# A change to a kernel

A Trainium2 kernel in raw Bass. Each change is traced through the code before it is run; then its result is given, and at the end why.

## The inputs

The reference program's inputs, by name, type and shape:

~~~text
L0_attn_x: float32 [4, 512, 128]
L0_attn_norm_w: float32 [2, 128]
L0_attn_in_proj_w: float32 [2, 512, 128]
L0_attn_conv_w: float32 [2, 256, 4]
L0_attn_conv_b: float32 [2, 256]
L0_attn_x_proj_w: float32 [2, 40, 256]
L0_attn_dt_w: float32 [2, 256, 8]
L0_attn_dt_b: float32 [2, 256]
L0_attn_A_log: float32 [2, 256, 16]
L0_attn_Dp: float32 [2, 256]
L0_attn_out_w: float32 [2, 128, 256]
L0_ffn_Wr: float32 [128, 8]
L0_ffn_br: float32 [8]
L0_ffn_W1: float32 [8, 128, 512]
L0_ffn_b1: float32 [8, 512]
L0_ffn_W2: float32 [8, 512, 128]
L0_ffn_b2: float32 [8, 128]
~~~

## The kernel

This version passes the check below. Parts that the changes do not touch are left out, as marked.

~~~python
from contextlib import ExitStack
import concourse.bass as bass
import numpy as np
from concourse import mybir
F32 = mybir.dt.float32
ALU = mybir.AluOpType
ACT = mybir.ActivationFunctionType
AX = mybir.AxisListType
TABLES = "natural_log_exp_and_others"
D = 128
NB = 4
L = 512
E = 8
F = 512
FT = F // 128
S1 = E * FT
TT = L // 128
EI = 256
ET = EI // 128
NS = 16
R = 8
KC = 4
NL = 2
CH = 64
NC = L // CH
UN = NC * ET
CW = NS * CH
HC = NC // 2
BETA = 0.6
EPS = 1e-5
ITERS = 25
SMALL = 1.0 / 32
XW = 32 + 2 * NS
PACK_IN = [("in_w", 2 * EI), ("xp", ET * XW), ("conv_w", ET * KC), ("conv_b", ET), ("dt_b", ET),
           ("a_log", ET * NS), ("norm_w", 1), ("dt_w", EI)]
PACK_OUT = [("out_w", ET * D), ("dp", ET)]
def columns(pack):
    at, col = 0, {}
    for name, n in pack:
        col[name] = at
        at += n
    return col, at
COL_IN, NW_IN = columns(PACK_IN)
COL_OUT, NW_OUT = columns(PACK_OUT)
class Ffn:
    def __init__(self, nc, x, src, out, dram, consts, tag):
        self.nc, self.x, self.src, self.out, self.dram, self.tag = nc, x, src, out, dram, tag
        self.consts = consts
    def build(self):
        nc, x, tag = self.nc, self.x, self.tag
        with ExitStack() as ctx:
            def sb(name, shape):
                return ctx.enter_context(nc.sbuf_tensor(f"{name}_{tag}", shape, F32))
            def sem(name):
                return ctx.enter_context(nc.semaphore(f"{name}_{tag}"))
            ps = ctx.enter_context(nc.psum_tensor(f"ps_{tag}", [128, 8, 512], F32))
            ps_hidden = [ps[:, 0, :], ps[:, 1, :]]
            ps_y = [ps[:, 2, :], ps[:, 3, :]]
            ps_gate = ps[:, 4, :]
            ps_logit = ps[:, 7, 0:NB * TT * E]
            ps_gT = ps[0:E, 5, :]
            w1 = sb("w1", [D, S1, 128])
            w2 = sb("w2", [128, S1, D])
            b1 = sb("b1", [128, S1])
            b2 = sb("b2", [D, E])
            wr = sb("wr", [D, E])
            br = sb("br", [128, E])
            ones = sb("ones", [128, 128])
            ident = sb("ident", [128, 128])
            sel = sb("sel", [E, E, 128])
            eps = sb("eps", [128, 1])
            xn = sb("xn", [D, NB, L])
            hidden = sb("hidden", [128, 4, L])
            yb = sb("yb", [D, E, L])
            prod = sb("prod", [D, L])
            acc = sb("acc", [D, L])
            G = NB * TT
# ... lines 78 to 80 left out
            gates = sb("gates", [128, G, E])
            mask = sb("mask", [128, G, E])
# ... lines 83 to 89 left out
            gT = sb("gT", [E, NB * L])
            s_x = sem("x_loaded")
            s_c = sem("constants_loaded")
            s_w1 = [sem(f"w1_{e}_loaded") for e in range(E)]
            s_w2 = [sem(f"w2_{e}_loaded") for e in range(E)]
# ... lines 95 to 98 left out
            s_lnv = sem("log_variance_ready")
            s_rs = sem("rstd_ready")
            s_xn = sem("normed_ready")
            s_log = sem("logits_ready")
            s_dve = sem("gating_step_done")
            s_exp = sem("gating_log_done")
            s_gates = sem("gates_ready")
            s_gt = sem("gates_transposed")
            s_gtc = sem("gates_copied")
            s_gb = sem("gate_broadcast")
            s_mm1 = sem("hidden_product_ready")
            s_h = sem("hidden_ready")
            s_mm2 = sem("hidden_used")
            s_y = sem("expert_output_ready")
# ... lines 113 to 115 left out
            s_out = sem("x_stored")
            s_passed = sem("wait_passed")
            LAG = 2
            with nc.Block() as block:
                @block.sync
                def _(sp):
                    if self.src is not None:
                        sp.dma_start(x[:, :, :], self.src).then_inc(s_x, 16)
                    for t, name in ((b1, "b1"), (b2, "b2"), (wr, "wr"), (ones, "ones"), (ident, "ident"), (sel, "sel"), (br, "br")):
                        src = self.dram[name]
                        sp.dma_start(t[tuple([slice(None)] * len(t.shape))], src).then_inc(s_c, 16)
                    for e in range(E):
                        sp.dma_start(w1[:, e * FT:(e + 1) * FT, :], self.dram["w1"][:, e * FT:(e + 1) * FT, :]).then_inc(s_w1[e], 16)
                        sp.dma_start(w2[:, e * FT:(e + 1) * FT, :], self.dram["w2"][:, e * FT:(e + 1) * FT, :]).then_inc(s_w2[e], 16)
                    if self.out is not None:
                        for c in range(NB):
                            sp.wait_ge(s_new, c + 1)
                            sp.dma_start(self.out[:, c, :], x[:, c, :]).then_inc(s_out, 16)
                        sp.wait_ge(s_out, 16 * NB)
                @block.tensor
                def _(pe):
                    if self.src is not None:
                        pe.wait_ge(s_x, 16)
                    pe.wait_ge(s_c, 16 * 7)
                    for c in range(NB):
                        pe.matmul(ps[:, c, :], ones[:, :], x[:, c, :], start=True, stop=True).then_inc(s_mean, 1)
                    for c in range(NB):
                        pe.wait_ge(s_sq, c + 1)
                        pe.matmul(ps[:, NB + c, :], ones[:, :], hidden[:, c, :], start=True, stop=True).then_inc(s_var, 1)
                    pe.wait_ge(s_xn, NB)
                    for t in range(NB * TT):
                        mm = pe.matmul(ps_logit[:, t * E:(t + 1) * E], xn[:, t // TT, (t % TT) * 128:(t % TT + 1) * 128], wr[:, :],
                                       start=True, stop=True)
                    mm.then_inc(s_log, 1)
                    def hidden_product(c, s):
                        if isinstance(c, int) and c == 0 and s % FT == 0:
                            pe.wait_ge(s_w1[s // FT], 16)
                        if not (isinstance(c, int) and c == 0 and s < 2):
                            pe.wait_ge(s_h, c * S1 + s - 1)
                        pe.matmul(ps_hidden[s % 2], w1[:, s, :], xn[:, bass.ds(c, 1), :], start=True, stop=True).then_inc(s_mm1, 1)
                    def expert_product(c, s):
                        e, f = s // FT, s % FT
                        if isinstance(c, int) and c == 0 and f == 0:
                            pe.wait_ge(s_w2[e], 16)
                        if f == 0 and not (isinstance(c, int) and c == 0 and e < 2):
                            pe.wait_ge(s_y, c * E + e - 1)
                        pe.wait_ge(s_h, c * S1 + s + 1)
                        mm = pe.matmul(ps_y[e % 2], w2[:, s, :], hidden[:, s % 4, :], start=(f == 0), stop=(f == FT - 1))
                        mm.then_inc(s_mm2, 1)
                    def gate_broadcast(c, e):
                        pe.wait_ge(s_prod, c * E + e + 1)
                        pe.sem_inc(s_passed, 1)
                        pe.matmul(ps_gate, sel[:, e, :], gT[:, bass.ds(c * L, L)], start=True, stop=True).then_inc(s_gb, 1)
                    def batch(c, gates_of):
                        for s in range(S1 + LAG):
                            if s < S1:
                                if gates_of is not None and s % FT == 0:
                                    gate_broadcast(gates_of, s // FT)
                                hidden_product(c, s)
                            if s >= LAG:
                                expert_product(c, s - LAG)
                    batch(0, None)
                    pe.wait_ge(s_gates, 1)
                    for c in range(NB):
                        if c:
                            pe.wait_ge(s_gtc, c)
                        for t in range(TT):
                            mm = pe.transpose(ps_gT[:, t * 128:(t + 1) * 128], gates[:, c * TT + t, :], ident[:, :])
                        mm.then_inc(s_gt, 1)
                    pe.wait_ge(s_gtc, NB)
                    with pe.Fori(1, NB) as c:
                        batch(c, c - 1)
                    for e in range(E):
                        gate_broadcast(NB - 1, e)
                @block.scalar
                def _(act):
                    act.preload_act_table_set(TABLES)
                    act.wait_ge(s_c, 16 * 7)
                    for c in range(NB):
                        act.wait_ge(s_xc, c + 1)
                        act.activation(hidden[:, c, :], yb[:, c, :], ACT.Square).then_inc(s_sq, 1)
                    for c in range(NB):
                        act.wait_ge(s_var, c + 1)
                        act.activation(yb[:, NB + c, :], ps[:, NB + c, :], ACT.Ln, bias=eps[:, 0:1]).then_inc(s_lnv, 1)
                    for c in range(NB):
                        act.wait_ge(s_lnv, c + 1)
                        act.activation(yb[:, NB + c, :], yb[:, NB + c, :], ACT.Exp, scale=-0.5).then_inc(s_rs, 1)
                    def relu(c, s):
                        act.wait_ge(s_mm1, c * S1 + s + 1)
                        if not (isinstance(c, int) and c == 0 and s < 4):
                            act.wait_ge(s_mm2, c * S1 + s - 3)
                        act.activation(hidden[:, s % 4, :], ps_hidden[s % 2], ACT.Relu, bias=b1[:, s:s + 1]).then_inc(s_h, 1)
                    def expert_out(c, e):
                        act.wait_ge(s_mm2, c * S1 + (e + 1) * FT)
                        if not (isinstance(c, int) and c == 0):
                            act.wait_ge(s_prod, (c - 1) * E + e + 2)
                        act.activation(yb[:, e, :], ps_y[e % 2], ACT.Identity, bias=b2[:, e:e + 1]).then_inc(s_y, 1)
                    def batch(c):
                        for s in range(S1 + LAG + 1):
                            if s < S1:
                                relu(c, s)
                            if s > LAG and (s - LAG - 1) % FT == FT - 1:
                                expert_out(c, (s - LAG - 1) // FT)
                    batch(0)
                    with act.Fori(1, NB) as c:
                        batch(c)
                @block.vector
                def _(dve):
                    dve.sem_inc(s_prod, 1)
                    dve.memset(eps[:, :], EPS).then_inc(s_dve, 1)
                    for c in range(NB):
                        dve.wait_ge(s_mean, c + 1)
                        dve.tensor_tensor(yb[:, c, :], x[:, c, :], ps[:, c, :], ALU.subtract).then_inc(s_xc, 1)
                    for c in range(NB):
                        dve.wait_ge(s_xc, c + 1)
                        dve.wait_ge(s_rs, c + 1)
                        dve.tensor_tensor(xn[:, c, :], yb[:, c, :], yb[:, NB + c, :], ALU.mult).then_inc(s_xn, 1)
                    done = [1]
                    def then(ins):
                        done[0] += 1
                        ins.then_inc(s_dve, 1)
                        dve.wait_ge(s_dve, done[0])
                    def wide(t):
                        return t[:, :].unsqueeze(2).broadcast_to([128, G, E])
# ... lines 240 to 244 left out
                    dve.wait_ge(s_c, 16 * 7)
# ... lines 246 to 263 left out
                    then(dve.tensor_tensor(z[:, :, :], z2[:, :, :], wide(step), ALU.mult))
                    dve.scalar_tensor_tensor(gates[:, :, :], z[:, :, :], 1e-9, z[:, :, :], ALU.is_gt, ALU.mult).then_inc(s_gates, 1)
                    for c in range(NB):
                        dve.wait_ge(s_gt, c + 1)
                        dve.tensor_copy(gT[:, c * L:(c + 1) * L], ps_gT).then_inc(s_gtc, 1)
                    def combine(c):
                        for e in range(E):
                            dve.wait_ge(s_gb, c * E + e + 1)
                            dve.wait_ge(s_y, c * E + e + 1)
                            if e == 0:
                                if not isinstance(c, int):
                                    dve.wait_ge(s_new, c)
                                dve.tensor_tensor(acc[:, :], yb[:, e, :], ps_gate, ALU.mult).then_inc(s_prod, 1)
                                continue
                            if e > 1:
                                dve.wait_ge(s_acc, c * (E - 1) + e - 1)
                            dve.tensor_tensor(prod[:, :], yb[:, e, :], ps_gate, ALU.mult).then_inc(s_prod, 1)
                            dve.wait_ge(s_prod, c * E + e + 2)
                            dve.tensor_tensor(acc[:, :], acc[:, :], prod[:, :], ALU.add).then_inc(s_acc, 1)
                        dve.wait_ge(s_acc, (c + 1) * (E - 1))
                        dve.scalar_tensor_tensor(x[:, bass.ds(c, 1), :], acc[:, :].unsqueeze(1), 0.5, x[:, bass.ds(c, 1), :], ALU.mult, ALU.add)\
                           .then_inc(s_new, 1)
                    combine(0)
                    with dve.Fori(1, NB) as c:
                        combine(c)
class Mamba:
    def __init__(self, nc, x, dram):
        self.nc, self.x, self.dram = nc, x, dram
    def build(self):
        nc, x, dram = self.nc, self.x, self.dram
        PAIRS = NL * NB
        with ExitStack() as ctx:
            def sb(name, shape):
                return ctx.enter_context(nc.sbuf_tensor(name, shape, F32))
            def sem(name):
                return ctx.enter_context(nc.semaphore(name))
            ps = ctx.enter_context(nc.psum_tensor("ps_m", [128, 8, 512], F32))
# ... lines 301 to 396 left out
            s_end = sem("m_x_updated")
            s_passed = {name: sem(f"m_wait_passed_{name}") for name in ("pe", "pool", "sp", "dve")}
            def wi(name, k=0, n=1, rows=128):
                at = COL_IN[name] + k
                return w_in[0:rows, at:at + n]
            def wo(p, name, k=0, n=1):
                at = COL_OUT[name] + k
                return w_out[p][:, at:at + n]
            def is0(i):
                return isinstance(i, int) and i == 0
# ... lines 407 to 418 left out
            with nc.Block() as block:
# ... lines 420 to 433 left out
                            sp.sem_inc(s_passed["sp"], 1)
# ... lines 435 to 438 left out
                            sp.sem_inc(s_passed["sp"], 1)
# ... lines 440 to 442 left out
                        sp.sem_inc(s_passed["sp"], 1)
# ... lines 444 to 449 left out
                        sp.sem_inc(s_passed["sp"], 1)
# ... lines 451 to 707 left out
                def _(pool):
                    def kernel_of(i, p, c):
                        if c == 0:
                            pool.wait_ge(s_xpc, i * 3 + 3)
                        if not (is0(i) and c < 2):
                            pool.wait_ge(s_v, (i * NC + c - 1) * ET)
                        if c > 1:
                            pool.wait_ge(s_ca, i * (NC - 1) + c - 1)
                        elif c == 0 and not is0(i):
                            pool.wait_ge(s_ca, i * (NC - 1))
                        pool.tensor_tensor(g[c % 2][0:CH, :, :], kern[:, :].unsqueeze(1).broadcast_to([CH, NS, CH]),
                                           bt[p][:, c, :].unsqueeze(2).broadcast_to([CH, NS, CH]), ALU.mult).then_inc(s_g, 1)
                    def first_decays(i, half):
                        pool.wait_ge(s_da, (i * 2 + half + 1) * ET * NS)
                        pool.sem_inc(s_passed["pool"], 1)
                        d0 = decay[:, half, :, :, :, 0].rearrange("p e c n -> p (e c n)")
                        pool.tensor_copy(decay0[:, half, :, :, :].rearrange("p e c n -> p (e c n)"), d0).then_inc(s_d0c, 1)
                        pool.wait_ge(s_d0c, i * 2 + half + 1)
                        pool.sem_inc(s_passed["pool"], 1)
                        pool.memset(d0, 0.0).then_inc(s_d0, 1)
                    def times_c(i, c, et):
                        if et == 0:
                            pool.wait_ge(s_cb[c], i * 16 + 16)
                        pool.wait_ge(s_scan, (i * NC + c) * ET + et + 1)
                        if not (is0(i) and c < 2):
                            pool.wait_ge(s_y, (i * NC + c - 2) * ET + et + 1)
                        pool.tensor_tensor(hc[(c % 2) * ET + et][:, :, :], h[et][:, :, :], cb[:, c, :, :], ALU.mult).then_inc(s_hc, 1)
                    def prologue():
                        pool.memset(zeros, 0.0).then_inc(s_init, 1)
                        pool.wait_ge(s_init, 1)
                        for et in range(ET):
                            pool.memset(cv[et][:, 0:KC - 1], 0.0).then_inc(s_init, 1)
                        pool.wait_ge(s_c, 16 * 5)
                        kernel_of(0, 0, 0)
                        first_decays(0, 0)
                    def slot(i, p, c, et, prev, more):
                        if et == 0:
                            if c < NC - 1:
                                kernel_of(i, p, c + 1)
                            elif more:
                                kernel_of(i + 1, 1 - p, 0)
                        if c * ET + et == 7:
                            first_decays(i, 1)
                        times_c(i, c, et)
                        if et == 0 and c == NC - 1 and more:
                            first_decays(i + 1, 0)
                    pairs(pool, prologue, slot, lambda: None)
                @block.vector
                def _(dve):
# ... lines 757 to 782 left out
                    def softplus(i, p, et):
                        n = (i * ET + et) * 6
                        dve.wait_ge(s_ex, i * ET + et + 1)
                        dve.tensor_scalar(sig[et][:, :], ex[:, :], SMALL, None, ALU.is_lt).then_inc(s_sd, 1)
                        dve.tensor_scalar(mag[:, :], ex[:, :], -1.0 / 4, 1.0 / 3, ALU.mult, ALU.add).then_inc(s_sd, 1)
                        dve.wait_ge(s_sd, n + 2)
                        dve.tensor_tensor(mag[:, :], mag[:, :], ex[:, :], ALU.mult).then_inc(s_sd, 1)
                        dve.wait_ge(s_sd, n + 3)
                        dve.scalar_tensor_tensor(mag[:, :], mag[:, :], -0.5, ex[:, :], ALU.add, ALU.mult).then_inc(s_sd, 1)
                        dve.wait_ge(s_sd, n + 4)
                        dve.scalar_tensor_tensor(mag[:, :], mag[:, :], 1.0, ex[:, :], ALU.add, ALU.mult).then_inc(s_sd, 1)
                        dve.wait_ge(s_sd, n + 5)
                        dve.wait_ge(s_sp, (i * ET + et) * 2 + 1)
                        dve.sem_inc(s_passed["dve"], 1)
                        dve.copy_predicated(lg[:, :], sig[et][:, :].bitcast(mybir.dt.uint32), mag[:, :]).then_inc(s_sd, 1)
                        dve.wait_ge(s_sd, n + 6)
                        dve.wait_ge(s_sp, (i * ET + et) * 2 + 2)
                        if et == 0 and not is0(i):
                            dve.wait_ge(s_da, i * 2 * ET * NS)
                        dve.tensor_tensor(delta[:, et, :], lin[et][:, :], lg[:, :], ALU.add).then_inc(s_delta, 1)
                        dve.wait_ge(s_delta, i * ET + et + 1)
                        dve.tensor_tensor(u[p][:, et, :], delta[:, et, :], xb[p][:, et, :], ALU.mult).then_inc(s_u, 1)
                    def reduce_states(i, c, et):
                        dve.wait_ge(s_hc, (i * NC + c) * ET + et + 1)
                        dve.tensor_reduce(y[:, et, c * CH:(c + 1) * CH], hc[(c % 2) * ET + et][:, :, :].rearrange("p n t -> p t n"),
                                          AX.X, ALU.add).then_inc(s_y, 1)
                    def gated_output(i, p, et):
                        dve.wait_ge(s_y, (i * NC + NC - 1) * ET + et + 1)
                        dve.wait_ge(s_wo[p], (i // 2) * 16 + 16 if isinstance(i, int) else (i >> 1) * 16 + 16)
                        dve.scalar_tensor_tensor(xb[p][:, et, :], xb[p][:, et, :], wo(p, "dp", et), y[:, et, :], ALU.mult, ALU.add)\
                           .then_inc(s_yd, 1)
                        dve.wait_ge(s_yd, i * ET + et + 1)
                        dve.tensor_tensor(sz[p][:, et, :], xb[p][:, et, :], sz[p][:, et, :], ALU.mult).then_inc(s_yg, 1)
                    def residual(i):
                        dve.wait_ge(s_op, i + 1)
                        at = bass.ds(i & (NB - 1), 1)
                        dve.tensor_tensor(a[:, at, :], a[:, at, :], bank_a.unsqueeze(1), ALU.add).then_inc(s_res, 1)
                    def prologue():
                        dve.memset(eps[:, :], EPS).then_inc(s_eps, 1)
                        for c in range(NB):
                            dve.wait_ge(s_mean, c + 1)
                            dve.tensor_tensor(ln_x(c), x[:, c, :], ps[:, c, :], ALU.subtract).then_inc(s_lnx, 1)
                        for c in range(NB):
                            dve.wait_ge(s_lnx, c + 1)
                            dve.wait_ge(s_lnrs, c + 1)
                            dve.tensor_tensor(a[:, c, :], ln_x(c), ln_rs(c), ALU.mult).then_inc(s_a, 1)
                        dve.wait_ge(s_a, NB)
                        normed(0)
# ... lines 831 to 838 left out
                    def slot(i, p, c, et, prev, more):
# ... lines 840 to 844 left out
                        if c:
                            t = i * (NC - 1) * ET * 2 + ((c - 1) * ET + et) * 2
                            dve.wait_ge(s_scan, un - 1)
                            dve.tensor_tensor(carry_in[:, :], decay0[:, half, et, ch, :], h[et][:, :, CH - 1], ALU.mult).then_inc(s_t0, 1)
                            reduce_states(i, c - 1, et)
                            dve.wait_ge(s_t0, t + 1)
                            dve.wait_ge(s_v, un + 1)
                            dve.tensor_tensor(ps_v[et][:, :, 0], ps_v[et][:, :, 0], carry_in[:, :], ALU.add).then_inc(s_t0, 1)
                            dve.wait_ge(s_t0, t + 2)
                        elif prev:
# ... lines 855 to 858 left out
                        dve.tensor_tensor_scan(h[et][:, :, :].rearrange("p n t -> p (n t)"),
                                               decay[:, half, et, ch, :, :].rearrange("p n t -> p (n t)"),
                                               ps_v[et].rearrange("p n t -> p (n t)"), 0.0, ALU.mult, ALU.add).then_inc(s_scan, 1)
                        if prev and k == 1:
                            for e2 in range(ET):
# ... lines 864 to 879 left out
                    def epilogue():
# ... lines 881 to 885 left out
                        dve.wait_ge(s_res, PAIRS)
                        dve.tensor_tensor(x[:, :, :], x[:, :, :], a[:, :, :], ALU.add).then_inc(s_end, 1)
                        dve.wait_ge(s_end, 1)
                    pairs(dve, prologue, slot, epilogue)
def macaron(nc, dram):
    with ExitStack() as ctx:
        x = ctx.enter_context(nc.sbuf_tensor("x_res", [D, NB, L], F32))
        Ffn(nc, x, dram["x"], None, dram, None, "f1").build()
        Mamba(nc, x, dram).build()
        Ffn(nc, x, None, dram["out"], dram, None, "f2").build()
def kernel(**inputs):
# ... lines 897 to 909 left out
    def tiles(v):
        return v.reshape(NL, ET, 128, -1).transpose(0, 2, 1, 3).reshape(NL, 128, -1)
# ... lines 912 to 914 left out
    parts = {
        "in_w": f["m_in_proj_w"].transpose(0, 2, 1),
        "xp": tiles(np.concatenate([xp[:, :, :R], np.zeros((NL, EI, 32 - R), np.float32), xp[:, :, R + NS:], xp[:, :, R:R + NS]], axis=2)),
        "out_w": tiles(f["m_out_w"].transpose(0, 2, 1)),
        "conv_w": tiles(f["m_conv_w"]),
        "conv_b": tiles(f["m_conv_b"]),
# ... lines 921 to 936 left out
    dram = {n: nc.dram_tensor(f"in_{n}", v.shape, F32, kind="ExternalInput").ap() for n, v in arrays.items()}
    dram["out"] = nc.dram_tensor("out_x", (D, NB, L), F32, kind="ExternalOutput").ap()
    dram["c_scratch"] = nc.dram_tensor("c_scratch", (NC, NS, CH), F32, kind="Internal").ap()
# ... lines 940 to 943 left out
~~~

## The check

Each version is built for the chip and then run in the instruction-level simulator with its race detector on. The run must end, and the outputs must be finite and agree with the reference within bounds. A version can fail by a data race, a semaphore race, a deadlock, NaN or inf, wrong values, a read of memory that it has not written, or a refusal by the build. The simulator fills memory that was never written with NaN and refuses most reads of bytes that still belong to an earlier tile.

## Change 1, to the kernel above

~~~diff
--- before.py
+++ after.py
@@ -3,6 +3,7 @@
 import numpy as np
 from concourse import mybir
 F32 = mybir.dt.float32
+F32R = mybir.dt.float32r
 ALU = mybir.AluOpType
 ACT = mybir.ActivationFunctionType
 AX = mybir.AxisListType
@@ -43,24 +44,30 @@
 COL_IN, NW_IN = columns(PACK_IN)
 COL_OUT, NW_OUT = columns(PACK_OUT)
 class Ffn:
-    def __init__(self, nc, x, src, out, dram, consts, tag):
+    def __init__(self, nc, x, src, out, dram, tag):
         self.nc, self.x, self.src, self.out, self.dram, self.tag = nc, x, src, out, dram, tag
-        self.consts = consts
     def build(self):
-        nc, x, tag = self.nc, self.x, self.tag
+        nc, x, tag, dram = self.nc, self.x, self.tag, self.dram
+        LAG = 3
+        RING = 4
+        G = NB * TT
+        HALF = S1 // 2
+        VEC = range(HALF + 1, S1 - LAG - 1, 2)
+        AHEAD = 2 * E
         with ExitStack() as ctx:
-            def sb(name, shape):
-                return ctx.enter_context(nc.sbuf_tensor(f"{name}_{tag}", shape, F32))
+            def sb(name, shape, dtype=F32):
+                return ctx.enter_context(nc.sbuf_tensor(f"{name}_{tag}", shape, dtype))
             def sem(name):
                 return ctx.enter_context(nc.semaphore(f"{name}_{tag}"))
             ps = ctx.enter_context(nc.psum_tensor(f"ps_{tag}", [128, 8, 512], F32))
             ps_hidden = [ps[:, 0, :], ps[:, 1, :]]
             ps_y = [ps[:, 2, :], ps[:, 3, :]]
-            ps_gate = ps[:, 4, :]
-            ps_logit = ps[:, 7, 0:NB * TT * E]
-            ps_gT = ps[0:E, 5, :]
-            w1 = sb("w1", [D, S1, 128])
-            w2 = sb("w2", [128, S1, D])
+            ps_gate = [ps[:, 4, :], ps[:, 5, :]]
+            ps_logit = ps[:, 7, 0:G * E]
+            ps_gT = ps[0:E, 7, :]
+            w = [sb("w1", [D, S1, 128]), sb("w2", [128, S1, D])]
+            wh = [sb(f"w{m + 1}_high", [128, S1, 128], F32R) for m in range(2)]
+            wl = [sb(f"w{m + 1}_low", [128, S1, 128], F32R) for m in range(2)]
             b1 = sb("b1", [128, S1])
             b2 = sb("b2", [D, E])
             wr = sb("wr", [D, E])
@@ -68,18 +75,21 @@
             ones = sb("ones", [128, 128])
             ident = sb("ident", [128, 128])
             sel = sb("sel", [E, E, 128])
+            selr = sb("sel_r", [E, E, 128], F32R)
             eps = sb("eps", [128, 1])
             xn = sb("xn", [D, NB, L])
-            hidden = sb("hidden", [128, 4, L])
-            yb = sb("yb", [D, E, L])
-            prod = sb("prod", [D, L])
+            xh = sb("xn_high", [D, NB, L], F32R)
+            xl = sb("xn_low", [D, NB, L], F32R)
+            hf = sb("hidden", [128, RING, L])
+            hh = sb("hidden_high", [128, RING, L], F32R)
+            hl = sb("hidden_low", [128, RING, L], F32R)
+            yb = sb("yb", [D, 2 * E, L])
+            prod = sb("prod", [D, 2, L])
             acc = sb("acc", [D, L])
-            G = NB * TT
             xs = sb("xs", [128, G, E])
             z = sb("z", [128, G, E])
             z2 = sb("z2", [128, G, E])
             gates = sb("gates", [128, G, E])
-            mask = sb("mask", [128, G, E])
             mx = sb("mx", [128, G])
             lo = sb("lo", [128, G])
             dm = sb("dm", [128, G])
@@ -87,153 +97,254 @@
             f_lo = sb("f_lo", [128, G])
             f_m = sb("f_m", [128, G])
             step = sb("step", [128, G])
-            gT = sb("gT", [E, NB * L])
-            s_x = sem("x_loaded")
+            g_tok = sb("gates_of_batch", [128, TT, E])
+            gh = sb("gates_high", [E, L], F32R)
+            gl = sb("gates_low", [E, L], F32R)
+            s_x = [sem(f"x{c}_loaded") for c in range(NB)] if self.src is not None else None
+            s_ones = sem("ones_loaded")
             s_c = sem("constants_loaded")
-            s_w1 = [sem(f"w1_{e}_loaded") for e in range(E)]
-            s_w2 = [sem(f"w2_{e}_loaded") for e in range(E)]
+            s_w = [sem(f"w_{e}_loaded") for e in range(E)]
             s_mean = sem("mean_ready")
             s_xc = sem("centred_ready")
             s_sq = sem("squares_ready")
             s_var = sem("variance_ready")
-            s_lnv = sem("log_variance_ready")
-            s_rs = sem("rstd_ready")
+            s_rs = sem("rstd_step")
             s_xn = sem("normed_ready")
+            s_part = sem("part_split")
+            s_ws = sem("weights_split")
+            s_xsp = sem("normed_split")
+            s_sel = sem("selectors_ready")
+            s_eps = sem("eps_filled")
             s_log = sem("logits_ready")
             s_dve = sem("gating_step_done")
-            s_exp = sem("gating_log_done")
             s_gates = sem("gates_ready")
+            s_gtok = sem("gates_of_batch_ready")
             s_gt = sem("gates_transposed")
+            s_gth = sem("gates_high_copied")
             s_gtc = sem("gates_copied")
             s_gb = sem("gate_broadcast")
             s_mm1 = sem("hidden_product_ready")
-            s_h = sem("hidden_ready")
+            s_hf = sem("hidden_ready")
+            s_hlp = sem("hidden_low_by_pool_ready")
+            s_hld = sem("hidden_low_by_vector_ready")
             s_mm2 = sem("hidden_used")
-            s_y = sem("expert_output_ready")
+            s_y = sem("expert_output_copied")
             s_prod = sem("gated_output_ready")
             s_acc = sem("gated_sum_ready")
             s_new = sem("x_updated")
-            s_out = sem("x_stored")
-            s_passed = sem("wait_passed")
-            LAG = 2
+            s_out = sem("x_stored") if self.out is not None else None
+            s_passed = sem("wait_passed_pe")
+            def is0(c):
+                return isinstance(c, int) and c == 0
+            def low_wait(eng, c, s):
+                mine = S1 - len(VEC)
+                if is0(c):
+                    eng.wait_ge(s_hlp, s + 1)
+                elif s > VEC[-1]:
+                    eng.wait_ge(s_hlp, c * mine + s + 1)
+                elif s in VEC:
+                    eng.wait_ge(s_hld, (c - 1) * len(VEC) + VEC.index(s) + 1)
+                else:
+                    eng.wait_ge(s_hlp, (c - 1) * mine + S1 + s + 1 - sum(v < s for v in VEC))
+            def low_part(eng, c, s, ready):
+                eng.wait_ge(s_hf, (c * S1 + s + 1) * 2)
+                if not (is0(c) and s < RING):
+                    eng.wait_ge(s_mm2, c * S1 + s + 1 - RING)
+                eng.tensor_tensor(hl[:, s % RING, :], hf[:, s % RING, :], hh[:, s % RING, :].bitcast(F32), ALU.subtract)\
+                   .then_inc(ready, 1)
+            OWN_GATES = E + 2
+            def own_step(e):
+                return max(OWN_GATES + 2 + e, e * FT + FT + LAG + 2)
             with nc.Block() as block:
                 @block.sync
                 def _(sp):
+                    sp.dma_start(ones[:, :], dram["ones"]).then_inc(s_ones, 16)
                     if self.src is not None:
-                        sp.dma_start(x[:, :, :], self.src).then_inc(s_x, 16)
-                    for t, name in ((b1, "b1"), (b2, "b2"), (wr, "wr"), (ones, "ones"), (ident, "ident"), (sel, "sel"), (br, "br")):
-                        src = self.dram[name]
-                        sp.dma_start(t[tuple([slice(None)] * len(t.shape))], src).then_inc(s_c, 16)
+                        for c in range(NB):
+                            sp.dma_start(x[:, c, :], self.src[:, c, :]).then_inc(s_x[c], 16)
+                    for t, name in ((wr, "wr"), (br, "br"), (sel, "sel"), (b1, "b1"), (b2, "b2"), (ident, "ident")):
+                        sp.dma_start(t[tuple([slice(None)] * len(t.shape))], dram[name]).then_inc(s_c, 16)
                     for e in range(E):
-                        sp.dma_start(w1[:, e * FT:(e + 1) * FT, :], self.dram["w1"][:, e * FT:(e + 1) * FT, :]).then_inc(s_w1[e], 16)
-                        sp.dma_start(w2[:, e * FT:(e + 1) * FT, :], self.dram["w2"][:, e * FT:(e + 1) * FT, :]).then_inc(s_w2[e], 16)
+                        for m in range(2):
+                            sp.dma_start(w[m][:, e * FT:(e + 1) * FT, :], dram[f"w{m + 1}"][:, e * FT:(e + 1) * FT, :]).then_inc(s_w[e], 16)
                     if self.out is not None:
                         for c in range(NB):
-                            sp.wait_ge(s_new, c + 1)
+                            sp.wait_ge(s_new, c + 2)
                             sp.dma_start(self.out[:, c, :], x[:, c, :]).then_inc(s_out, 16)
                         sp.wait_ge(s_out, 16 * NB)
                 @block.tensor
                 def _(pe):
-                    if self.src is not None:
-                        pe.wait_ge(s_x, 16)
-                    pe.wait_ge(s_c, 16 * 7)
+                    pe.wait_ge(s_ones, 16)
                     for c in range(NB):
+                        if self.src is not None:
+                            pe.wait_ge(s_x[c], 16)
                         pe.matmul(ps[:, c, :], ones[:, :], x[:, c, :], start=True, stop=True).then_inc(s_mean, 1)
                     for c in range(NB):
                         pe.wait_ge(s_sq, c + 1)
-                        pe.matmul(ps[:, NB + c, :], ones[:, :], hidden[:, c, :], start=True, stop=True).then_inc(s_var, 1)
+                        pe.matmul(ps[:, NB + c, :], ones[:, :], hf[:, c, :], start=True, stop=True).then_inc(s_var, 1)
                     pe.wait_ge(s_xn, NB)
-                    for t in range(NB * TT):
+                    pe.wait_ge(s_c, 16 * 6)
+                    for t in range(G):
                         mm = pe.matmul(ps_logit[:, t * E:(t + 1) * E], xn[:, t // TT, (t % TT) * 128:(t % TT + 1) * 128], wr[:, :],
                                        start=True, stop=True)
                     mm.then_inc(s_log, 1)
                     def hidden_product(c, s):
-                        if isinstance(c, int) and c == 0 and s % FT == 0:
-                            pe.wait_ge(s_w1[s // FT], 16)
-                        if not (isinstance(c, int) and c == 0 and s < 2):
-                            pe.wait_ge(s_h, c * S1 + s - 1)
-                        pe.matmul(ps_hidden[s % 2], w1[:, s, :], xn[:, bass.ds(c, 1), :], start=True, stop=True).then_inc(s_mm1, 1)
+                        if is0(c) and s % FT == 0:
+                            pe.wait_ge(s_ws, s // FT + 1)
+                        if is0(c) and s == 0:
+                            pe.wait_ge(s_xsp, 1)
+                        if not (is0(c) and s < 2):
+                            pe.wait_ge(s_hf, (c * S1 + s - 1) * 2)
+                            pe.sem_inc(s_passed, 1)
+                        at = bass.ds(c, 1)
+                        pe.matmul(ps_hidden[s % 2], wh[0][:, s, :], xh[:, at, :], start=True, stop=False)
+                        pe.matmul(ps_hidden[s % 2], wh[0][:, s, :], xl[:, at, :], start=False, stop=False)
+                        pe.matmul(ps_hidden[s % 2], wl[0][:, s, :], xh[:, at, :], start=False, stop=True).then_inc(s_mm1, 1)
                     def expert_product(c, s):
                         e, f = s // FT, s % FT
-                        if isinstance(c, int) and c == 0 and f == 0:
-                            pe.wait_ge(s_w2[e], 16)
-                        if f == 0 and not (isinstance(c, int) and c == 0 and e < 2):
+                        if f == 0 and not (is0(c) and e < 2):
                             pe.wait_ge(s_y, c * E + e - 1)
-                        pe.wait_ge(s_h, c * S1 + s + 1)
-                        mm = pe.matmul(ps_y[e % 2], w2[:, s, :], hidden[:, s % 4, :], start=(f == 0), stop=(f == FT - 1))
-                        mm.then_inc(s_mm2, 1)
+                        low_wait(pe, c, s)
+                        pe.matmul(ps_y[e % 2], wh[1][:, s, :], hh[:, s % RING, :], start=(f == 0), stop=False)
+                        pe.matmul(ps_y[e % 2], wl[1][:, s, :], hh[:, s % RING, :], start=False, stop=False)
+                        pe.matmul(ps_y[e % 2], wh[1][:, s, :], hl[:, s % RING, :], start=False, stop=(f == FT - 1)).then_inc(s_mm2, 1)
+                    def gate_transposes(c):
+                        pe.wait_ge(s_gtok, c + 1)
+                        pe.sem_inc(s_passed, 1)
+                        for t in range(TT):
+                            mm = pe.transpose(ps_gT[:, t * 128:(t + 1) * 128], g_tok[:, t, :], ident[:, :])
+                        mm.then_inc(s_gt, 1)
                     def gate_broadcast(c, e):
-                        pe.wait_ge(s_prod, c * E + e + 1)
+                        if e == 0:
+                            pe.wait_ge(s_gtc, c + 1)
+                        pe.wait_ge(s_prod, AHEAD + c * E + e - 1)
                         pe.sem_inc(s_passed, 1)
-                        pe.matmul(ps_gate, sel[:, e, :], gT[:, bass.ds(c * L, L)], start=True, stop=True).then_inc(s_gb, 1)
-                    def batch(c, gates_of):
-                        for s in range(S1 + LAG):
-                            if s < S1:
-                                if gates_of is not None and s % FT == 0:
-                                    gate_broadcast(gates_of, s // FT)
-                                hidden_product(c, s)
-                            if s >= LAG:
-                                expert_product(c, s - LAG)
-                    batch(0, None)
-                    pe.wait_ge(s_gates, 1)
-                    for c in range(NB):
-                        if c:
-                            pe.wait_ge(s_gtc, c)
-                        for t in range(TT):
-                            mm = pe.transpose(ps_gT[:, t * 128:(t + 1) * 128], gates[:, c * TT + t, :], ident[:, :])
-                        mm.then_inc(s_gt, 1)
-                    pe.wait_ge(s_gtc, NB)
-                    with pe.Fori(1, NB) as c:
-                        batch(c, c - 1)
-                    for e in range(E):
-                        gate_broadcast(NB - 1, e)
+                        pe.matmul(ps_gate[e % 2], selr[:, e, :], gh[:, :], start=True, stop=False)
+                        pe.matmul(ps_gate[e % 2], selr[:, e, :], gl[:, :], start=False, stop=True).then_inc(s_gb, 1)
+                    def products(c, s):
+                        hidden_product(c, s)
+                        if s >= LAG:
+                            expert_product(c, s - LAG)
+                        elif not is0(c):
+                            expert_product(c - 1, S1 + s - LAG)
+                    for s in range(S1):
+                        products(0, s)
+                    pe.wait_ge(s_xsp, NB)
+                    with pe.Fori(1, NB - 1) as c:
+                        for s in range(S1):
+                            if s == HALF - 2:
+                                gate_transposes(c - 1)
+                            products(c, s)
+                            if s >= HALF and s % 2 == 0:
+                                gate_broadcast(c - 1, (s - HALF) // 2)
+                    gate_transposes(NB - 2)
+                    for s in range(S1):
+                        products(NB - 1, s)
+                        if 1 <= s <= E:
+                            gate_broadcast(NB - 2, s - 1)
+                        if s == OWN_GATES:
+                            gate_transposes(NB - 1)
+                        for e in range(E - 1):
+                            if s == own_step(e) - 1:
+                                gate_broadcast(NB - 1, e)
+                    for s in range(S1 - LAG, S1):
+                        expert_product(NB - 1, s)
+                    gate_broadcast(NB - 1, E - 1)
                 @block.scalar
                 def _(act):
                     act.preload_act_table_set(TABLES)
-                    act.wait_ge(s_c, 16 * 7)
+                    act.wait_ge(s_eps, 1)
                     for c in range(NB):
                         act.wait_ge(s_xc, c + 1)
-                        act.activation(hidden[:, c, :], yb[:, c, :], ACT.Square).then_inc(s_sq, 1)
+                        act.activation(hf[:, c, :], yb[:, c, :], ACT.Square).then_inc(s_sq, 1)
                     for c in range(NB):
                         act.wait_ge(s_var, c + 1)
-                        act.activation(yb[:, NB + c, :], ps[:, NB + c, :], ACT.Ln, bias=eps[:, 0:1]).then_inc(s_lnv, 1)
+                        act.activation(yb[:, NB + c, :], ps[:, NB + c, :], ACT.Ln, bias=eps[:, 0:1]).then_inc(s_rs, 1)
                     for c in range(NB):
-                        act.wait_ge(s_lnv, c + 1)
+                        act.wait_ge(s_rs, c + 1)
                         act.activation(yb[:, NB + c, :], yb[:, NB + c, :], ACT.Exp, scale=-0.5).then_inc(s_rs, 1)
                     def relu(c, s):
                         act.wait_ge(s_mm1, c * S1 + s + 1)
-                        if not (isinstance(c, int) and c == 0 and s < 4):
-                            act.wait_ge(s_mm2, c * S1 + s - 3)
-                        act.activation(hidden[:, s % 4, :], ps_hidden[s % 2], ACT.Relu, bias=b1[:, s:s + 1]).then_inc(s_h, 1)
+                        if not (is0(c) and s < RING):
+                            act.wait_ge(s_mm2, c * S1 + s + 1 - RING)
+                        act.activation(hf[:, s % RING, :], ps_hidden[s % 2], ACT.Relu, bias=b1[:, s:s + 1]).then_inc(s_hf, 1)
+                        act.activation(hh[:, s % RING, :], ps_hidden[s % 2], ACT.Relu, bias=b1[:, s:s + 1]).then_inc(s_hf, 1)
                     def expert_out(c, e):
                         act.wait_ge(s_mm2, c * S1 + (e + 1) * FT)
-                        if not (isinstance(c, int) and c == 0):
-                            act.wait_ge(s_prod, (c - 1) * E + e + 2)
-                        act.activation(yb[:, e, :], ps_y[e % 2], ACT.Identity, bias=b2[:, e:e + 1]).then_inc(s_y, 1)
+                        if not is0(c):
+                            act.wait_ge(s_prod, AHEAD + (c - 2) * E + e + 1)
+                        act.activation(yb[:, bass.ds((c & 1) * E + e, 1), :], ps_y[e % 2].unsqueeze(1), ACT.Identity, bias=b2[:, e:e + 1])\
+                           .then_inc(s_y, 1)
                     def batch(c):
-                        for s in range(S1 + LAG + 1):
-                            if s < S1:
-                                relu(c, s)
+                        for s in range(S1):
+                            relu(c, s)
                             if s > LAG and (s - LAG - 1) % FT == FT - 1:
                                 expert_out(c, (s - LAG - 1) // FT)
+                            if s == LAG and not is0(c):
+                                expert_out(c - 1, E - 1)
+                    act.wait_ge(s_c, 16 * 6)
                     batch(0)
                     with act.Fori(1, NB) as c:
                         batch(c)
+                    expert_out(NB - 1, E - 1)
+                @block.gpsimd
+                def _(pool):
+                    for s in range(S1):
+                        low_part(pool, 0, s, s_hlp)
+                    with pool.Fori(1, NB) as c:
+                        for s in range(S1):
+                            if s not in VEC:
+                                low_part(pool, c, s, s_hlp)
                 @block.vector
                 def _(dve):
-                    dve.sem_inc(s_prod, 1)
-                    dve.memset(eps[:, :], EPS).then_inc(s_dve, 1)
+                    parts = [0]
+                    def split(high, low, full, done):
+                        def first():
+                            dve.tensor_copy(high, full).then_inc(s_part, 1)
+                            parts[0] += 1
+                        def second():
+                            dve.wait_ge(s_part, parts[0])
+                            dve.tensor_tensor(low, full, high.bitcast(F32), ALU.subtract).then_inc(*done)
+                        return [first, second]
+                    def split_weights(e):
+                        steps = []
+                        for m in range(2):
+                            at = slice(e * FT, (e + 1) * FT)
+                            first, second = split(wh[m][:, at, :], wl[m][:, at, :], w[m][:, at, :], (s_ws, 1) if m else (s_part, 1))
+                            def wait_then(first=first):
+                                dve.wait_ge(s_w[e], 32)
+                                first()
+                            def and_count(second=second, m=m):
+                                second()
+                                parts[0] += 1 - m
+                            steps += [wait_then, and_count]
+                        return steps
+                    def split_normed(c):
+                        return split(xh[:, c, :], xl[:, c, :], xn[:, c, :], (s_xsp, 1))
+                    dve.sem_inc(s_prod, AHEAD)
+                    dve.sem_inc(s_new, 1)
+                    dve.memset(eps[:, :], EPS).then_inc(s_eps, 1)
                     for c in range(NB):
                         dve.wait_ge(s_mean, c + 1)
                         dve.tensor_tensor(yb[:, c, :], x[:, c, :], ps[:, c, :], ALU.subtract).then_inc(s_xc, 1)
                     for c in range(NB):
                         dve.wait_ge(s_xc, c + 1)
-                        dve.wait_ge(s_rs, c + 1)
+                        dve.wait_ge(s_rs, NB + c + 1)
                         dve.tensor_tensor(xn[:, c, :], yb[:, c, :], yb[:, NB + c, :], ALU.mult).then_inc(s_xn, 1)
-                    done = [1]
+                    dve.wait_ge(s_xn, NB)
+                    for op in split_normed(0) + split_weights(0):
+                        op()
+                    fillers = []
+                    for e in range(1, E):
+                        fillers += split_weights(e)
+                    for c in range(1, NB):
+                        fillers += split_normed(c)
+                    done = [0]
                     def then(ins):
                         done[0] += 1
                         ins.then_inc(s_dve, 1)
+                        if fillers:
+                            fillers.pop(0)()
                         dve.wait_ge(s_dve, done[0])
                     def wide(t):
                         return t[:, :].unsqueeze(2).broadcast_to([128, G, E])
@@ -242,7 +353,6 @@
                         then(dve.scalar_tensor_tensor(z2[:, :, :], z[:, :, :], 0.0, z[:, :, :], ALU.max, ALU.mult))
                         then(dve.tensor_reduce(out[:, :], z2[:, :, :], AX.X, ALU.add))
                     dve.wait_ge(s_log, 1)
-                    dve.wait_ge(s_c, 16 * 7)
                     lg = ps_logit.rearrange("p (g e) -> p g e", e=E)
                     then(dve.tensor_tensor(z[:, :, :], lg, br[:, :].unsqueeze(1).broadcast_to([128, G, E]), ALU.add))
                     then(dve.tensor_scalar(xs[:, :, :], z[:, :, :], 0.5, None, ALU.mult))
@@ -263,29 +373,59 @@
                     then(dve.reciprocal(step[:, :], f_m[:, :]))
                     then(dve.tensor_tensor(z[:, :, :], z2[:, :, :], wide(step), ALU.mult))
                     dve.scalar_tensor_tensor(gates[:, :, :], z[:, :, :], 1e-9, z[:, :, :], ALU.is_gt, ALU.mult).then_inc(s_gates, 1)
-                    for c in range(NB):
+                    def gates_of(c):
+                        dve.tensor_copy(g_tok[:, :, :], gates[:, bass.ds(c * TT, TT), :]).then_inc(s_gtok, 1)
+                    def split_gates(c):
                         dve.wait_ge(s_gt, c + 1)
-                        dve.tensor_copy(gT[:, c * L:(c + 1) * L], ps_gT).then_inc(s_gtc, 1)
-                    def combine(c):
+                        dve.tensor_copy(gh[:, :], ps_gT).then_inc(s_gth, 1)
+                        dve.wait_ge(s_gth, c + 1)
+                        dve.tensor_tensor(gl[:, :], ps_gT, gh[:, :].bitcast(F32), ALU.subtract).then_inc(s_gtc, 1)
+                    def combine(c, e):
+                        dve.wait_ge(s_gb, c * E + e + 1)
+                        dve.wait_ge(s_y, c * E + e + 1)
+                        y_e = yb[:, bass.ds((c & 1) * E + e, 1), :]
+                        if e == 0:
+                            dve.wait_ge(s_new, c + 1)
+                            dve.tensor_tensor(acc[:, :].unsqueeze(1), y_e, ps_gate[e % 2].unsqueeze(1), ALU.mult).then_inc(s_prod, 1)
+                            return
+                        if e > 2:
+                            dve.wait_ge(s_acc, c * (E - 1) + e - 2)
+                        dve.tensor_tensor(prod[:, e % 2, :].unsqueeze(1), y_e, ps_gate[e % 2].unsqueeze(1), ALU.mult).then_inc(s_prod, 1)
+                        dve.wait_ge(s_prod, AHEAD + c * E + e + 1)
+                        if e > 1:
+                            dve.wait_ge(s_acc, c * (E - 1) + e - 1)
+                        dve.tensor_tensor(acc[:, :], acc[:, :], prod[:, e % 2, :], ALU.add).then_inc(s_acc, 1)
+                        if e == E - 1:
+                            dve.wait_ge(s_acc, (c + 1) * (E - 1))
+                            dve.scalar_tensor_tensor(x[:, bass.ds(c, 1), :], acc[:, :].unsqueeze(1), 0.5, x[:, bass.ds(c, 1), :],
+                                                     ALU.mult, ALU.add).then_inc(s_new, 1)
+                    dve.wait_ge(s_c, 16 * 6)
+                    dve.tensor_copy(selr[:, :, :], sel[:, :, :]).then_inc(s_sel, 1)
+                    dve.wait_ge(s_gates, 1)
+                    dve.wait_ge(s_sel, 1)
+                    with dve.Fori(1, NB - 1) as c:
+                        gates_of(c - 1)
+                        for s in range(HALF - 1, S1):
+                            if s in VEC:
+                                low_part(dve, c, s, s_hld)
+                            if s == HALF - 1:
+                                split_gates(c - 1)
+                            if s >= HALF and s % 2 == 0:
+                                combine(c - 1, (s - HALF) // 2)
+                    gates_of(NB - 2)
+                    split_gates(NB - 2)
+                    for s in range(S1 + LAG + E):
+                        if s in VEC:
+                            low_part(dve, NB - 1, s, s_hld)
+                        if 1 <= s <= E:
+                            combine(NB - 2, s - 1)
+                        if s == OWN_GATES - 1:
+                            gates_of(NB - 1)
+                        if s == OWN_GATES:
+                            split_gates(NB - 1)
                         for e in range(E):
-                            dve.wait_ge(s_gb, c * E + e + 1)
-                            dve.wait_ge(s_y, c * E + e + 1)
-                            if e == 0:
-                                if not isinstance(c, int):
-                                    dve.wait_ge(s_new, c)
-                                dve.tensor_tensor(acc[:, :], yb[:, e, :], ps_gate, ALU.mult).then_inc(s_prod, 1)
-                                continue
-                            if e > 1:
-                                dve.wait_ge(s_acc, c * (E - 1) + e - 1)
-                            dve.tensor_tensor(prod[:, :], yb[:, e, :], ps_gate, ALU.mult).then_inc(s_prod, 1)
-                            dve.wait_ge(s_prod, c * E + e + 2)
-                            dve.tensor_tensor(acc[:, :], acc[:, :], prod[:, :], ALU.add).then_inc(s_acc, 1)
-                        dve.wait_ge(s_acc, (c + 1) * (E - 1))
-                        dve.scalar_tensor_tensor(x[:, bass.ds(c, 1), :], acc[:, :].unsqueeze(1), 0.5, x[:, bass.ds(c, 1), :], ALU.mult, ALU.add)\
-                           .then_inc(s_new, 1)
-                    combine(0)
-                    with dve.Fori(1, NB) as c:
-                        combine(c)
+                            if s == own_step(e):
+                                combine(NB - 1, e)
 class Mamba:
     def __init__(self, nc, x, dram):
         self.nc, self.x, self.dram = nc, x, dram
@@ -890,9 +1030,9 @@
 def macaron(nc, dram):
     with ExitStack() as ctx:
         x = ctx.enter_context(nc.sbuf_tensor("x_res", [D, NB, L], F32))
-        Ffn(nc, x, dram["x"], None, dram, None, "f1").build()
+        Ffn(nc, x, dram["x"], None, dram, "f1").build()
         Mamba(nc, x, dram).build()
-        Ffn(nc, x, None, dram["out"], dram, None, "f2").build()
+        Ffn(nc, x, None, dram["out"], dram, "f2").build()
 def kernel(**inputs):
     import concourse.bacc as _bacc
     from concourse.bass_utils import run_bass_kernel_spmd as _run
~~~

### Trace

1. The diff, hunk by hunk.
- Header: `F32R` is added and `consts` is dropped. `LAG` goes 2→3, with `RING`=4, `G`=16, `HALF`=16, `VEC`=range(17,28,2)={17,19,21,23,25,27} and `AHEAD`=16.
- PSUM: gate banks become 4 and 5; logits and `ps_gT` share bank 7.
- SBUF: F32R high/low tiles for weights, `xn`, hidden and gates; `yb` doubles to 16 slots, `prod` to 2; `mask` and `gT` go; `g_tok` is added.
- Semaphores: per-batch `s_x`, `s_w[e]` to 32, `s_ones`, and `s_c` to 96. `s_hf` rises by 2 per relu; `s_hlp`/`s_hld` count the low parts.
- Sync, tensor, scalar and vector streams are rewritten, and a gpsimd stream is added.
- Vector gating: a filler is popped in each `then`, and the `s_c` wait goes.
- Callers drop an argument.

2. Does SBUF fit? Bytes per partition: six weight tiles 98304; `ones`+`ident` 1024; `sel`+`selr` 8192; `xn,xh,xl` 24576; `hf,hh,hl` 24576; `yb` 32768; `prod` 4096; `acc` 2048; `xs,z,z2,gates` 2048; `gh,gl` 4096; `x_res` 8192. That is 209920. Small tiles: 128+32+32+32+4+128, plus seven of 64 (one of them on an unprinted line), give 804. Total 210724, against about 208 KiB. It fits with about 2 KiB left.

3. Operand legality. The gpsimd `low_part` reads `hf` and `hh` and writes `hl`, all SBUF. The Trainium skill's PSUM page bars GpSimd from PSUM, and none of these is PSUM. Each F32R matmul has both operands F32R and N=512 fp32, exactly one bank. Each high tile is written as F32R by its producer and read as F32 through `bitcast`. For accumulation, each group has `start=True` only on its first matmul, and the groups in banks 2 and 3 are in different banks.

4. Prologue. `eps` is covered by `act.wait_ge(s_eps, 1)`. `s_rs` gets four Ln increments and then four Exp increments from one engine; Exp c waits c+1, and the vector engine waits `NB + c + 1`, which is Exp c. `br` is read after `s_log`, and the tensor queue passed `s_c` 96 before the logits. Those lines cover the removed wait.

5. Weight splits. `s_w[e]` gets two DMAs, 32 in all, and the wait is for 32. For m=0 the second step increments `s_part` and `parts` is advanced by 1; for m=1 it increments `s_ws`. The pops stay in order, so each wait names its own copy. There are 28+6=34 fillers. The `then` calls are partly on unprinted lines, so whether all 34 pop is not shown, though `ITERS` is 25.

6. Hidden ring. For (1,5), relu waits `s_mm2` ≥ 32+5+1-4=34, which is product (1,1), the former user of slot 1. `hidden_product(c,s)` waits `s_hf` ≥ 2(32c+s-1), so both relus of s-2 have left the bank. Are the low counts right? `mine`=26. For (1,29), pool has made 32+30-6=56, and the formula gives 26+30=56. For (0,29) reached through register c-1, it gives 30, correct. For (2,16): 26+32+17-0=75, and the pool count is 32+26+17=75. For (1,19) the vector count is 2, index 1 plus 1. These agree.

7. Output slots. `expert_out(2,e)` reuses slot e and waits `s_prod` ≥ 16+e+1, which is product (0,e). `expert_out(1,e)` waits 9+e, met by `AHEAD`, and its slots 8..15 have no pending reader. Setup use of `yb` ended before `s_xn` reached 4, which precedes `s_mm1`.

8. Gate tiles in the loop. `gates_of` overwrites `g_tok` after the previous `split_gates` waited on `s_gt`. `gh`/`gl` are rewritten after `s_gt` c+1, and the transposes stand behind the earlier broadcasts on the tensor queue, where the TensorE page says matmuls complete in program order. After the first gate transposes, bank 7 is rewritten only after `s_gtc` was awaited at e=0. For c=1: `combine(0,0)` needs the broadcast issued after tensor s=16; low part 17 follows and is needed by the tensor queue at s=20. No circular wait here.

9. The last batch needs its own schedule: are all eight gate broadcasts issued? `own_step(e)` is `max(OWN_GATES + 2 + e, e * FT + FT + LAG + 2)`. With E=8, `OWN_GATES`=10; with FT=4 and LAG=3 the second term is 4e+9.
 - e=0: max(12,9)=12
 - e=1: max(13,13)=13
 - e=2: 17
 - e=3: 21
 - e=4: 25
 - e=5: 29
 - e=6: 33
 - e=7: 37

10. Tensor side: `for s in range(S1)` runs s=0..31 and tests `s == own_step(e) - 1` for e in 0..6. The hits are s=11, 12, 16, 20, 24 and 28 for e=0..5. For e=6 the step is 32, outside the range. The code after the loop issues only `expert_product` for 29..31 and then `gate_broadcast(NB - 1, E - 1)`. So `gate_broadcast(3, 6)` is never emitted.

11. Does another line replace it? `s_gb` is incremented only in `gate_broadcast`. The Fori loop issues 16, batch 2 issues 8 at s=1..8, batch 3 issues six plus the final one. The sum is 16+8+6+1=31.

12. Vector side: `range(S1 + LAG + E)` is 0..42, so it includes steps 33 and 37, and all eight combines are emitted. After `combine(3,5)`, `s_prod`=16+30=46. The final broadcast waits 16+24+7-1=46, passes, writes bank 5 and raises `s_gb` to 31. `combine(3,6)` waits 24+6+1=31, passes on that increment, and multiplies by bank 4, which still holds e=4. Those values are wrong but finite, and that read is ordered after the e=4 broadcast.

13. `combine(3,7)` waits `s_gb` ≥ 24+7+1=32. The total is 31 and the tensor queue has nothing further to issue. The vector engine stops there in "f1", before the final `s_new` increment, so the block never ends. Every schedule meets this.

14. Weighing. The ring, low-part counts and slots close on printed lines, and so does space but for one tile of 64. The missing broadcast comes from 4·6+9-1=32 missing the bound 31, and it leaves one wait short by one. The misused gate in `combine(3,6)` never reaches a compared output, since the wait for 32 blocks first. The forecast is a deadlock on `s_gb` in the first Ffn.

Verdict before the run: it deadlocks (chance of passing: 3 in 100).

### Result

The version deadlocked.

~~~text
DeadlockException: Deadlock detected!
simulate(): machine quiescent with 5 timeline(s) still parked — deadlock:
  The program has branches, so an instruction said to be still to come may never run.
  Core 0: DVE is stuck at I-3009 (EventSemaphore, just before kernel.py:393): gate_broadcast_f1 (Sem132) is 31 and must be >= 32. Everything found on this core that adds to it has run; PE I-1369 (Matmult, kernel.py:223) is the last in program order.
  Core 0: ACT is stuck at I-3022 (EventSemaphore, just before kernel.py:778): barrier_Pool_Activation_PE_DVE_SP_release (Sem97) is 0 and must be >= 1. PL I-3031 (EventSemaphore, just before kernel.py:876) would add 4, but comes 1 instruction after I-3030, where PL is stuck; 2 more instructions would add to it.
  Core 0: SP is stuck at I-3028 (EventSemaphore, just before kernel.py:563): barrier_Pool_Activation_PE_DVE_SP_release (Sem97) is 0 and must be >= 1. PL I-3031 (EventSemaphore, just before kernel.py:876) would add 4, but comes 1 instruction after I-3030, where PL is stuck; 2 more instructions would add to it.
  Core 0: PL is stuck at I-3030 (EventSemaphore, just before kernel.py:876): barrier_Pool_Activation_PE_DVE_SP_gather (Sem96) is 3 and must be >= 4. DVE I-3025 (Drain, just before kernel.py:961) would add 1, but comes 6 instructions after I-3009, where DVE is stuck; 8 more instructions would add to it.
  ... the rest is left out
~~~

## Trying a fix

Steps 9 to 13 found this fault: `gate_broadcast_f1` at 31 of 32, DVE stuck, the final PE `Matmult` already run. The repair must emit `gate_broadcast(NB - 1, E - 2)` once, between broadcasts 5 and 7. The tail after the loop supplies it without moving any vector step.

~~~diff
--- before.py
+++ after.py
@@ -250,4 +250,5 @@
                     for s in range(S1 - LAG, S1):
                         expert_product(NB - 1, s)
+                    gate_broadcast(NB - 1, E - 2)
                     gate_broadcast(NB - 1, E - 1)
                 @block.scalar
~~~

The broadcasts now total 32. The added one waits for `s_prod` at 16+24+6-1=45, which `combine(3,4)` reaches without it, so bank 4 is free; the last one still waits for 46. Each `combine` then gets its own bank and count, and no wait closes a circle. The remaining risk lies behind the first block: the second Ffn, its stores and the F32R split's accuracy had not been reached. The schedule there is the same, so a pass is likely. Chance of passing: 88 in 100.

The patched version passed the check.

The run confirms that 32 broadcasts end both Ffn blocks with values in bounds; on a chip the patched version was not run. The patch cures the fault and gives up no part of the change. It fits these constants only: the loop over `range(E - 1)` still tests expert 6, so constants that bring `own_step(6)` to 32 or less would issue that broadcast twice.

## Why change 1 failed

The rule comes from the code and the message: a wait above the sum of all increments never ends. A chip would hang as well (not run).

Before the change one loop after the batches, `for e in range(E)` around `gate_broadcast(NB - 1, e)`, issued all eight broadcasts of the last batch, so no step formula had to meet a loop bound.

The trace in hindsight. The forecast was right, and steps 9 to 11 decided it. That the program was built agrees with step 2's finding that it fits.

Step 12's second fault, `combine(3, 6)` released by expert 7's broadcast and reading expert 4's gates in bank 4, was not reported. The patched version lacks it, because it issues expert 6 before expert 7. Step 5 left open, on left-out lines, whether all 34 fillers are popped. The message settles it: the tensor queue got past `pe.wait_ge(s_xsp, NB)`, and the last filler makes the fourth increment of `s_xsp`. The patched version passes with those lines unchanged.

To carry over. When a software-pipelined schedule is written twice, once per engine with different loop bounds, evaluate the step formula for every item against each loop's last index, and compare total increments with the highest wait.
